# A change to a kernel

A Trainium2 kernel in raw Bass. Each change is traced through the code before it is run; then its result is given, and at the end why.

## The inputs

From the reference program:

~~~python
kernel_name = 'mk_gnn_resnorm_d2_gnn_r8_3b9643'
~~~

The reference program's inputs, by name, type and shape:

~~~text
x: float32 [6250, 48]
src: int32 [200000]
dst: int32 [200000]
edge_attr_40: float32 [200000, 40]
edge_weight: float32 [200000]
node_type_119: int32 [6250]
node_vec: float32 [6250]
L0_gnn_Wq: float32 [4, 48, 48]
L0_gnn_gq: float32 [4, 48]
L0_gnn_bq: float32 [4, 48]
L0_gnn_Wk: float32 [4, 48, 48]
L0_gnn_gk: float32 [4, 48]
L0_gnn_bk: float32 [4, 48]
L0_gnn_Wm: float32 [4, 48, 48]
L0_gnn_Wu: float32 [4, 96, 48]
L0_gnn_go: float32 [4, 48]
L0_gnn_bo: float32 [4, 48]
L0_gnn_F1W: float32 [40, 48]
L0_gnn_F1b: float32 [48]
L0_gnn_F2W: float32 [48, 48]
L0_gnn_F2b: float32 [48]
L0_gnn_gn: float32 [48]
L0_gnn_bn: float32 [48]
L0_gnn_emb: float32 [119, 32]
L0_gnn_adapt: float32 [32, 32]
~~~

## The kernel

This version passes the check below. Parts that the changes do not touch are left out, as marked.

~~~python
import concourse.bass as bass
import numpy as np
from concourse import mybir
from contextlib import ExitStack, contextmanager
F32 = mybir.dt.float32
BF16 = mybir.dt.bfloat16
F16 = mybir.dt.float16
I32 = mybir.dt.int32
ALU = mybir.AluOpType
ACT = mybir.ActivationFunctionType
AX = mybir.AxisListType.X
P = 128
N = 6250
E = 200000
H = 48
RBF = 40
LAYERS = 4
G = 32
NELEM = 119
STEPS = 5
RING = 0.2
ALPHA = 0.8
HI = -(-N // P)
NP = HI * P
ADJR = 3
NB = 4
GA = 25
TURNS = HI // ADJR
assert TURNS * ADJR == HI - 1
LASTN = N - (HI - 1) * P
GRP = 8
KE = -(-E // (P * GRP)) * GRP
NG = KE // GRP
PADS = P * KE - E
RECR = 4
assert NG % RECR == 0
T = KE + HI - 1
TG = T // GRP
assert TG * GRP == T
RK = 4
BODIES = TG // RK
LEFT = TG - RK * BODIES
assert LEFT == 2
CHB = 4
CHUNKS = -(-T // P)
assert CHB * RK * GRP == P and (CHUNKS - 1) * CHB <= BODIES
TP = CHUNKS * P
PARS = 16 * 17
REC = RBF + H + 3
W0 = H + G + 1
W1 = H + 1
WK = 2 * H + 2
QW = 3 * H
UPG = 5
UL = TG * UPG
UC = -(-UL // P)
assert LAYERS * UL >= HI * HI + T - HI
UVN = 4 * 1056
CW = -(-HI * HI // P)
UPAD = P * CW - HI * HI
assert (LAYERS - 1) * UL + UC * P + 2 * UPAD <= UVN
PART = 16.0
assert P * T < PART * 2 ** 16
BIG = 1e30
NT = [(a, min(a + 3, HI)) for a in range(0, HI, 3)]
NNT = len(NT)
def done(eng, ins, signal, value):
    ins.then_inc(signal, 1)
    eng.wait_ge(signal, value)
class Steps:
    def __init__(self, eng, signal):
        self.eng, self.sem, self.base, self.k = eng, signal, 0, 0
    def __call__(self, ins):
        self.k += 1
        ins.then_inc(self.sem, 1)
        self.eng.wait_ge(self.sem, self.base + self.k)
    def start(self, ins):
        self.k += 1
        ins.then_inc(self.sem, 1)
        return self.k
    def after(self, k):
        self.eng.wait_ge(self.sem, self.base + k)
    @contextmanager
    def loop(self, n, per):
        base, k = self.base, self.k
        with self.eng.Fori(0, n) as i:
            self.base, self.k = base + k + i * per, 0
            yield i
            assert self.k == per, (self.k, per)
        self.base, self.k = base, k + n * per
def bc(ap, axis, n):
    a = ap.unsqueeze(axis)
    shape = list(a.shape)
    shape[axis] = n
    return a.to_broadcast(shape)
def build(nc, io, out):
    ctx = ExitStack()
    with ctx:
        def sem(name):
            return ctx.enter_context(nc.semaphore(name))
        def dram(name, shape, dt=F32):
            return nc.dram_tensor(name, shape, dt, kind="Internal").ap()
        def sbx(c):
            return lambda name, shape, dt=F32: c.enter_context(nc.sbuf_tensor(name, shape, dt))
# ... lines 105 to 148 left out
        mult = sb("mult", [P, HI])
# ... lines 150 to 225 left out
        lay = ExitStack()
        sbl = sbx(lay)
        ARENA = HI * (3 * H + WK)
        arena = sbl("arena", [P, ARENA])
        def part_of(lo, n):
            return arena[:, lo:lo + n]
        qkm = part_of(0, HI * 3 * H).rearrange("p (h c) -> p h c", c=3 * H)
        kt = part_of(HI * 3 * H, HI * WK).rearrange("p (h c) -> p h c", c=WK)
        Gk = part_of(0, RK * GRP * WK).rearrange("p (r s c) -> p r s c", r=RK, s=GRP)
        G0 = part_of(0, RK * GRP * W0).rearrange("p (r s c) -> p r s c", r=RK, s=GRP)
        at = RK * GRP * WK
        Qx = part_of(at, RK * GRP * QW // 2).bitcast(BF16).rearrange("p (r s c) -> p r s c", r=RK, s=GRP)
        at += RK * GRP * QW // 2
        prod = part_of(at, GRP * H).rearrange("p (s c) -> p s c", c=H)
        at += GRP * H
        xw = part_of(at, GRP * W1).rearrange("p (s c) -> p s c", c=W1)
        at += GRP * W1
        xr = part_of(at, GRP * W1).rearrange("p (s c) -> p s c", c=W1)
        at += GRP * W1
        xb = part_of(at, 3 * GRP * W1).bitcast(BF16).rearrange("p (q k s c) -> p q k s c", q=2, k=3, s=GRP)
        at += 3 * GRP * W1
        sA = part_of(at, HI * W1).rearrange("p (h c) -> p h c", c=W1)
        recL = part_of(at, RK * GRP * REC).rearrange("p (r s c) -> p r s c", r=RK, s=GRP)
        assert at + max(HI * W1, RK * GRP * REC) <= ARENA
        edT = part_of(0, TP)
        edB = [part_of(2048 * (k + 1), 2048).rearrange("p (c e) -> p c e", e=2 * P) for k in range(2)]
        UW = UC * P
        ui, uj, uf, ut, uJ = (part_of(UW * k, UW) for k in range(5))
        ust = part_of(5 * UW, 2 * UW).rearrange("p (c e) -> p c e", e=2 * P)
        assert 7 * UW <= ARENA and TP <= 2048 and 3 * 2048 <= ARENA
        att = sbl("att", [P, RK, GRP, RBF])
        oh4 = sbl("oh4", [P, RK, GRP, P], BF16)
        oh4T = sbl("oh4T", [P, RK, GRP, P], BF16)
        srcT = sbl("srcT", [P, TP])
        uvb = sbl("uvb", [P, UW])
        keepU = sbl("keepU", [P, UW])
# ... lines 262 to 269 left out
        cmul = sbl("cmul", [P, GRP])
        S = sbl("S", [P, 2, GRP])
# ... lines 272 to 276 left out
        NM = sbl("NM", [P, 2, GRP], BF16)
        D = sbl("D", [P, 2, 2 * GRP])
        Ex = sbl("Ex", [P, 2, 2 * GRP])
# ... lines 280 to 286 left out
        wide = [ctx.enter_context(nc.psum_tensor(f"wide{i}", [P, 1024], F32)) for i in range(2)]
        bank = [ctx.enter_context(nc.psum_tensor(f"bank{i}", [P, 512], F32)) for i in range(4)]
        class s:
# ... lines 290 to 306 left out
            dve_step = sem("dve_step")
# ... lines 308 to 310 left out
            e_mm = sem("e_mm")
            ed_T = sem("ed_T")
            ed_cp = sem("ed_cp")
            ed_out = sem("ed_out")
            ed_ready = sem("ed_ready")
            emb_g = sem("emb_g")
            exp_ready = sem("exp_ready")
            g_ready = sem("g_ready")
            gk_free = sem("gk_free")
            gk_in = [sem(f"gk_in{c}") for c in range(RK)]
            go = sem("go")
            h_all = sem("h_all")
            h_mm = sem("h_mm")
            h_oh = sem("h_oh")
            h_ready = sem("h_ready")
            hi_ready = sem("hi_ready")
            iota = sem("iota")
            k_ready = sem("k_ready")
            keys = sem("keys")
            ld = [sem(f"ld{c}") for c in range(RK)]
            lists_ready = sem("lists_ready")
            lo_ready = sem("lo_ready")
            m_T = sem("m_T")
            m_aT = sem("m_aT")
            m_f1 = sem("m_f1")
            m_f2 = sem("m_f2")
            m_hid = sem("m_hid")
            m_split = sem("m_split")
            mid_ready = sem("mid_ready")
            mult_ready = sem("mult_ready")
            nodes = sem("nodes")
            null = sem("null")
            oh_out = [sem(f"oh_out{c}") for c in range(RK)]
            oh_ready = sem("oh_ready")
            ot_cp = sem("ot_cp")
            p_T = sem("p_T")
            p_Tc = sem("p_Tc")
            p_done = sem("p_done")
            p_mm = sem("p_mm")
            par = sem("par")
            pe_agg = sem("pe_agg")
            pe_m = sem("pe_m")
            pe_ot = sem("pe_ot")
            pe_q = sem("pe_q")
            pe_sT = sem("pe_sT")
            pe_sel = sem("pe_sel")
            pe_u = sem("pe_u")
            pre_mm = sem("pre_mm")
            prop_T = sem("prop_T")
            prop_cp = sem("prop_cp")
            prop_mm = sem("prop_mm")
            q_g = sem("q_g")
            q_ready = sem("q_ready")
            q_w = sem("q_w")
            qi_ld = sem("qi_ld")
            qx_ld = [sem(f"qx_ld{c}") for c in range(RK)]
            px_ready = sem("px_ready")
            r_ready = sem("r_ready")
            rec_fill = sem("rec_fill")
            rec_gate = sem("rec_gate")
            rec_in = [sem(f"rec_in{k}") for k in range(RECR)]
            rec_ld = [sem(f"rec_ld{c}") for c in range(RK)]
            rec_out = [sem(f"rec_out{k}") for k in range(RECR)]
            result = sem("result")
            rk_T = sem("rk_T")
            rk_cnt = sem("rk_cnt")
            rk_cp = sem("rk_cp")
            rk_eq = sem("rk_eq")
            rk_eqm = sem("rk_eqm")
            rk_g = sem("rk_g")
            rk_oh = sem("rk_oh")
            rk_sel = sem("rk_sel")
            run_ready = sem("run_ready")
# ... lines 384 to 387 left out
            st_out = [sem(f"st_out{q}") for q in range(2)]
            st_ready = sem("st_ready")
            std_ready = sem("std_ready")
            stored = sem("stored")
# ... lines 392 to 409 left out
            x_ready = sem("x_ready")
            xp_ready = sem("xp_ready")
# ... lines 412 to 429 left out
        HG = HI * GRP
        uses = [BODIES + (1 if c < LEFT else 0) for c in range(RK)]
        def by_node(ap):
            return ap[1:NP + 1].rearrange("(h p) c -> p h c", p=P)
        def flat(ap):
            return ap.rearrange("p s c -> p (s c)")
        def load_edges(eng, tile, src, signal):
            eng.dma_start(tile[0:P - 1, :], src[0:(P - 1) * KE].rearrange("(p t) -> p t", t=KE)).then_inc(signal, 16)
            eng.dma_start(tile[P - 1:P, :], src[E - KE:E].unsqueeze(0)).then_inc(signal, 16)
        def load_nodes(eng, tile, src, signal):
            spec = "(h p) c -> p h c" if len(src.shape) == 2 else "(h p) -> p h"
            eng.dma_start(tile[:, 0:HI - 1], src[0:(HI - 1) * P].rearrange(spec, p=P),
                          allow_slow_non_contiguous=len(src.shape) == 1).then_inc(signal, 16)
            eng.dma_start(tile[0:LASTN, HI - 1:HI], src[(HI - 1) * P:N].unsqueeze(1)).then_inc(signal, 16)
        @block.sync
        def _(sp):
# ... lines 446 to 464 left out
            for n, t in lnn.items():
                sp.dma_start(t[:, :, :], io["L0_gnn_" + n].unsqueeze(0).unsqueeze(0).to_broadcast([P, 1, H])).then_inc(s.par, 16)
            sp.dma_start(tab0[0:1, :], zero[0:1, 0:W0]).then_inc(s.null, 16)
            sp.dma_start(stD[P * T:P * T + 1, :], zero[0:1, 0:W1]).then_inc(s.null, 16)
            sp.dma_start(tabK[0:1, :], nullK[:, :]).then_inc(s.null, 16)
            def load_rec(b, g):
                cols = bass.ds(GRP * g, GRP)
                for lo, hi in ((0, 112), (112, P - 1)):
                    sp.dma_start(rec[lo:hi, b, :, 0:RBF], ea_v[lo:hi, cols, :]).then_inc(s.rec_in[b], 16)
                sp.dma_start(rec[P - 1:P, b, :, 0:RBF], ea_l[:, cols, :]).then_inc(s.rec_in[b], 16)
# ... lines 475 to 481 left out
            sp.wait_ge(s.tiles_ready, 1)
            sp.dma_start(tileD.rearrange("(c p) a -> p (c a)", p=P), tci[:, :], allow_slow_non_contiguous=True).then_inc(s.tile_out, 16)
            sp.wait_ge(s.tile_out, 16)
            sp.dma_start(irow[:, :], tileD[0:T].rearrange("t a -> a t").to_broadcast([P, T])).then_inc(s.tile_ld, 16)
            def next_tiles(k):
                sp.dma_start(qst[:, :], tileD[bass.ds(P * k, P), :]).then_inc(s.qi_ld, 16)
# ... lines 488 to 496 left out
            for b in range(RECR):
                sp.wait_ge(s.rec_out[b], 16 * GRP * (NG // RECR))
            def blocks_out(ps, k):
                sp.wait_ge(s.q_g, 16 * CHUNKS * ps + 16 * k + 16)
                sp.sem_inc(s.go, 1)
                sp.dma_start(Qexp[bass.ds(P * k, P), :], stage).then_inc(s.q_w, 16)
                next_tiles(k + 1)
            def load_q(ps, i, c, k):
                sp.wait_ge(s.q_w, 16 * CHUNKS * ps + 16 * k + 16)
                sp.sem_inc(s.go, 1)
                sp.dma_start(Qx[:, c, :, :], Qexp[bass.ds(GRP * (RK * i + c), GRP), :].rearrange("t (p c) -> p t c", p=P)).then_inc(s.qx_ld[c], 16)
            def load_l0(i, c):
                sp.dma_start(flat(recL[:, c, :, :]), rec_v[:, bass.ds(GRP * REC * (RK * i + c), GRP * REC)]).then_inc(s.rec_ld[c], 16)
            def l0_beat(i, c, k):
                sp.wait_ge(s.x_ready, RK * i + c + 1)
                sp.wait_ge(s.oh_out[c], 48 * i + 48)
                sp.sem_inc(s.go, 1)
                load_l0(i + 1, c)
                load_q(0, i + 1, c, k)
# ... lines 516 to 535 left out
            sp.wait_ge(s.umarked, 16 * 2 * CW)
            sp.dma_start(tslot[:, :], udest[0:LAYERS * UL].rearrange("(i q) a -> q (i a)", q=UPG), allow_slow_non_contiguous=True).then_inc(s.dest_ld, 16)
            for c in range(RK):
                sp.wait_ge(s.oh_out[c], 48 * uses[c])
            sp.wait_ge(s.slots_ready, 1)
            with sp.Fori(0, LAYERS) as L:
                def load_ring(i, c):
                    tiles = GRP * (RK * i + c)
                    sp.dma_start(flat(att[:, c, :, :]), att_v[:, bass.ds(RBF * tiles, GRP * RBF)]).then_inc(s.ld[c], 16)
                    sp.dma_start(flat(oh4[:, c, :, :]), ohD[:, bass.ds(P * tiles, GRP * P)]).then_inc(s.ld[c], 16)
                    sp.dma_start(flat(oh4T[:, c, :, :]), ohTD[:, bass.ds(P * tiles, GRP * P)]).then_inc(s.ld[c], 16)
                def counts_out(i, c):
                    q = c % 2
                    for j in range(UPG):
                        slot = sp.value_load(tslot[j:j + 1, bass.ds(TG * L + RK * i + c, 1)], min_val=0, max_val=NP * HI + 2 * UPG)
                        if j == 0:
                            sp.wait_ge(s.cnt_done, TG * L + RK * i + c + 2)
                        sp.dma_start(adj[bass.ds(slot, P, HI), :], acc[:, UPG * q + j, :]).then_inc(s.cnt_out[q], 16)
                def beat(i, c, k):
                    if k is not None:
                        sp.wait_ge(s.pe_agg, TG * L + TG + RK * i + c)
                        sp.sem_inc(s.go, 1)
                        n = (c + RK - 1) // RK
                        load_ring(i + n, (c + RK - 1) % RK)
                        load_q(L + 1, i + n, (c + RK - 1) % RK, k)
                    counts_out(i, c)
                sp.wait_ge(s.pe_agg, TG * L + TG)
                sp.sem_inc(s.go, 1)
                sp.dma_start(uvb[:, :], uval[bass.ds(UL * L, UW), :].rearrange("u a -> a u").to_broadcast([P, UW])).then_inc(s.uv_ld, 16)
# ... lines 565 to 589 left out
                def row(i, k):
                    sp.wait_ge(s.adj_used, HI * L + ADJR * i + k % ADJR + 1)
                    sp.dma_start(adjr[:, k, :], adj_v[bass.ds(ADJR * i + k % ADJR, 1), :, :].rearrange("i p c -> p (i c)")).then_inc(s.adj_in[k], 16)
# ... lines 593 to 601 left out
        def _(pool):
# ... lines 603 to 616 left out
            with pool.Fori(0, NG // RECR) as i:
                for b in range(RECR):
# ... lines 619 to 621 left out
                    for j in range(GRP):
                        pool.indirect_dma_start(recS[:, :], bass.IndirectOffsetOnAxis(pst[:, b, j:j + 1], 0),
                                                rec[:, b, j, :], None).then_inc(s.rec_out[b], 16)
            def blocks(ps, k):
                pool.wait_ge(s.qi_ld, 16 * CHUNKS * ps + 16 * k + 16)
                if not (isinstance(ps, int) and isinstance(k, int)):
                    pool.wait_ge(s.q_w, 16 * CHUNKS * ps + 16 * k)
                pool.sem_inc(s.go, 1)
                pool.indirect_dma_start(stage, None, tabQ[:, :], bass.IndirectOffsetOnAxis(qst[:, 0:1], 0)).then_inc(s.q_g, 16)
            def l0_beat(i, c):
                pool.wait_ge(s.rec_ld[c], 16 * i + 16)
                pool.sem_inc(s.go, 1)
                for j in range(GRP):
                    pool.indirect_dma_start(G0[:, c, j, :], None, tab0[:, :],
                                            bass.IndirectOffsetOnAxis(recLi[:, c, j, REC - 2:REC - 1], 0)).then_inc(s.gk_in[c], 16)
            def picks(ps):
                for q in range(2):
                    pool.wait_ge(s.st_out[q], 1 + 8 * TG * ps + 8 * TG)
                pool.sem_inc(s.go, 1)
                for hi in range(HI):
                    pool.indirect_dma_start(sA[:, hi, :], None, stD[:, :],
                                            bass.IndirectOffsetOnAxis(lasti[:, hi:hi + 1], 0)).then_inc(s.st_g, 16)
            def groups(ps, beat):
                blocks(ps, 0)
                with pool.Fori(0, CHUNKS - 1) as k:
                    for m in range(CHB):
                        for c in range(RK):
                            beat(CHB * k + m, c)
                        if m == 0:
                            blocks(ps, k + 1)
                for i in range(CHB * (CHUNKS - 1), BODIES + 1):
                    for c in range(RK):
                        if RK * i + c < TG:
                            beat(i, c)
# ... lines 656 to 660 left out
                def beat(i, c):
                    pool.wait_ge(s.gk_free, (TG + RK) * L + RK * i + c + 1)
                    pool.sem_inc(s.go, 1)
                    for j in range(GRP):
                        pool.indirect_dma_start(Gk[:, c, j, :], None, tabK[:, :],
                                                bass.IndirectOffsetOnAxis(stg[:, c, j:j + 1], 0)).then_inc(s.gk_in[c], 16)
# ... lines 667 to 677 left out
        def _(act):
# ... lines 679 to 684 left out
            act.dma_start(recS.rearrange("(p r) c -> p (r c)", p=P).rearrange("p (a z) -> p a z", z=T),
                          bc(zero[:, :], 1, REC)).then_inc(s.zeroed, 16)
            act.wait_ge(s.dist_ready, 1)
            done(act, nc.scalar.activation(cw[:, :], cw[:, :], ACT.Sin, bias=halfpi[:, 0:1], scale=-float(np.pi) / 6.0), s.acts_ready, 1)
# ... lines 689 to 692 left out
            for g, (lo, hi) in enumerate(NT):
                act.wait_ge(s.e_T, g + 1)
                nc.scalar.copy(ebT[:, 0:(hi - lo) * P], bank[1][0:G, 0:(hi - lo) * P]).then_inc(s.e_Tc, 1)
                act.wait_ge(s.e_mm, g + 1)
                nc.scalar.copy(t0[:, lo:hi, H:H + G], bank[0][:, 0:(hi - lo) * G].rearrange("p (j c) -> p j c", c=G)).then_inc(s.e_done, 1)
            with act.Fori(0, NG // RECR) as i:
                for b in range(RECR):
                    g, o = RECR * i + b, b % 2
                    act.wait_ge(s.rk_T, g + 1)
                    nc.scalar.copy(flat(ohtb[o][:, :, :]), bank[3][:, :].bitcast(BF16)[0:HI, :]).then_inc(s.rk_cp, 1)
                    nc.scalar.mul(flat(oht16[o][:, :, :]), bank[3][:, :].bitcast(BF16)[0:HI, :], PART).then_inc(s.rk_cp, 1)
                    for m in range(2):
                        act.wait_ge(s.m_T, 2 * g + m + 1)
                        nc.scalar.copy(aT[m][:, :], bank[m][0:RBF, :]).then_inc(s.m_aT, 1)
                    for m in range(2):
                        act.wait_ge(s.m_f1, 2 * g + m + 1)
                        nc.scalar.activation(hid[m][0:H, :], wide[1][0:H, 512 * m:512 * m + 512], ACT.Silu, bias=f1b[:, 0:1]).then_inc(s.m_hid, 1)
                    for m in range(2):
                        act.wait_ge(s.m_f2, 2 * g + m + 1)
                        nc.scalar.copy(rec[:, b, 4 * m:4 * m + 4, RBF:RBF + H], bank[m][:, 0:4 * H].rearrange("p (j c) -> p j c", c=H)).then_inc(s.rec_gate, 1)
            def state_out(ps, i, c):
                q, g = c % 2, RK * i + c
                act.wait_ge(s.st_ready, TG * ps + g + 1)
                act.dma_start(st_v[:, bass.ds(GRP * W1 * g, GRP * W1)], flat(st[:, q, :, :])).then_inc(s.st_out[q], 16)
            def turned_out(i, c):
                g = RK * i + c
                act.wait_ge(s.pe_ot, g + 1)
                nc.scalar.copy(flat(oh4T[:, c, :, :]), turned).then_inc(s.ot_cp, 1)
                act.dma_start(ohD[:, bass.ds(GRP * P * g, GRP * P)], flat(oh4[:, c, :, :])).then_inc(s.oh_out[c], 16)
                act.dma_start(att_v[:, bass.ds(GRP * RBF * g, GRP * RBF)].rearrange("p (s c) -> p s c", c=RBF), recL[:, c, :, 0:RBF]).then_inc(s.oh_out[c], 16)
                act.wait_ge(s.ot_cp, g + 1)
                act.dma_start(ohTD[:, bass.ds(GRP * P * g, GRP * P)], flat(oh4T[:, c, :, :])).then_inc(s.oh_out[c], 16)
            def parts(ready, hi_at, c):
                q = c % 2
                act.wait_ge(ready, hi_at)
                nc.scalar.copy(flat(xb[:, q, 0, :, :]), flat(xw)).then_inc(s.hi_ready, 1)
            def middle(at, c):
                act.wait_ge(s.r_ready, at)
                nc.scalar.copy(flat(xb[:, c % 2, 1, :, :]), flat(xr)).then_inc(s.mid_ready, 1)
            def l0_beat(i, c):
                parts(s.x_ready, RK * i + c + 1, c)
                n = (c + 1) // RK
                if not (isinstance(i, int) and RK * i + c + 1 >= TG):
                    turned_out(i + n, (c + 1) % RK)
                middle(RK * i + c + 1, c)
                if not (isinstance(i, int) and RK * i + c == 0):
                    state_out(0, i if c else i - 1, (c - 1) % RK)
            turned_out(0, 0)
            for c in range(RK):
                l0_beat(0, c)
            with act.Fori(0, BODIES - 1) as i:
                for c in range(RK):
                    l0_beat(i + 1, c)
            for c in range(LEFT):
                l0_beat(BODIES, c)
            state_out(0, BODIES, LEFT - 1)
            def root(n):
                act.wait_ge(s.var_ready, n)
                done(act, nc.scalar.activation(n2[:, :], n1[:, :], ACT.Sqrt, bias=epsc[:, 0:1], scale=1.0 / H), s.std_ready, n)
            root(1)
            with act.Fori(0, LAYERS) as L:
                for g, (lo, hi) in enumerate(NT):
                    act.wait_ge(s.p_T, NNT * L + g + 1)
                    if g >= 2:
                        act.wait_ge(s.p_mm, NNT * L + g - 1)
                    nc.scalar.copy(hT[0:H, g % 2, 0:(hi - lo) * P], bank[g % 2][0:H, 0:(hi - lo) * P]).then_inc(s.p_Tc, 1)
                root(3 * L + 2)
                root(3 * L + 3)
                def beat(i, c):
                    w, q = TG * L + RK * i + c, c % 2
                    act.wait_ge(s.pe_sT, w + 1)
                    nc.scalar.copy(sT[:, :], bank[2][0:2 * GRP, 0:P // 2].bitcast(BF16)).then_inc(s.sT_ready, 1)
                    act.wait_ge(s.d_ready, w + 1)
                    nc.scalar.activation(Ex[:, q, :], D[:, q, :], ACT.Exp).then_inc(s.exp_ready, 1)
                    parts(s.xp_ready, w + 1, c)
                    middle(w + TG + 1, c)
                    if not (isinstance(i, int) and RK * i + c == 0):
                        state_out(L + 1, i if c else i - 1, (c - 1) % RK)
                for c in range(RK):
                    beat(0, c)
                with act.Fori(0, BODIES - 1) as i:
                    for c in range(RK):
                        beat(i + 1, c)
                for c in range(LEFT):
                    beat(BODIES, c)
                state_out(L + 1, BODIES, LEFT - 1)
                for g, (lo, hi) in enumerate(NT):
                    act.wait_ge(s.u_T, NNT * L + g + 1)
                    if g >= 2:
                        act.wait_ge(s.u_mm, NNT * L + g - 1)
                    nc.scalar.copy(hT[:, g % 2, 0:(hi - lo) * P], bank[g % 2][0:2 * H, 0:(hi - lo) * P]).then_inc(s.u_Tc, 1)
                root(3 * L + 4)
            root(3 * LAYERS + 2)
            with act.Fori(0, STEPS) as L:
                act.wait_ge(s.g_ready, L + 1)
                def take(i, k):
                    act.wait_ge(s.adj_used, HI * L + ADJR * i + k % ADJR + 1)
                    nc.scalar.copy(blk[:, k, :], t1[:, bass.ds(ADJR * i + k % ADJR, 1), :].rearrange("p i c -> p (i c)")).then_inc(s.blk_ready, 1)
                with act.Fori(0, TURNS) as i:
                    for k in range(ADJR):
# ... lines 793 to 795 left out
                for q in range(len(prop)):
                    n = min(NB, GA - NB * q) * P
                    m = 64 + H if NB * q < HI - GA else H
                    nc.scalar.copy(sums[0:m, q * NB * P:q * NB * P + n], prop[q][0:m, 0:n]).then_inc(s.prop_cp, 1)
            root(3 * LAYERS + 3)
        @block.tensor
        def _(pe):
# ... lines 803 to 815 left out
            for k in (1, 2):
                nc.tensor.matmul(bank[k][:, 0:HI], zb[:, 0:P], zb[:, 0:HI], start=False, stop=True).then_inc(s.h_all, 1)
            pe.wait_ge(s.cnt_ready, 1)
            nc.tensor.matmul(bank[3][:, 0:HI], tlb[:, :], triu[0:HI, 0:HI], start=True, stop=True)
            nc.tensor.matmul(bank[3][:, 64:64 + HI], tlb[:, :], triui[0:HI, 0:HI], start=True, stop=True)
            nc.tensor.matmul(bank[0][0:HI, 0:2], triu[0:HI, 0:HI], cs[:, 0:2], start=True, stop=True).then_inc(s.pre_mm, 1)
            pe.wait_ge(s.cnt_ready, 2)
            nc.tensor.matmul(bank[0][0:HI, 2:4], triu[0:HI, 0:HI], cs[:, 2:4], start=True, stop=True).then_inc(s.pre_mm, 1)
            pe.wait_ge(s.run_ready, 1)
            pe.wait_ge(s.par, PARS)
# ... lines 826 to 839 left out
            def turn(b, g):
                pe.wait_ge(s.rk_oh, g + 1)
                pe.sem_inc(s.go, 1)
                for j in range(GRP):
                    last = nc.tensor.transpose(bank[3][:, :].bitcast(BF16)[0:HI, j * P:(j + 1) * P], ohh[b][:, 0, j, :], identb[:, :])
                last.then_inc(s.rk_T, 1)
            turn(0, 0)
            with pe.Fori(0, NG // RECR) as i:
                for b in range(RECR):
# ... lines 849 to 867 left out
                    for m in range(2):
                        pe.wait_ge(s.m_aT, 2 * g + m + 1)
                        pe.sem_inc(s.go, 1)
                        nc.tensor.matmul(wide[1][0:H, 512 * m:512 * m + 512], f1w[:, :], aT[m][:, :], start=True, stop=True).then_inc(s.m_f1, 1)
                    pe.wait_ge(s.rk_eqm, g + 1)
                    pe.sem_inc(s.go, 1)
                    for j in range(GRP):
                        at = bank[2][:, j * HI:(j + 1) * HI]
                        nc.tensor.matmul(at, eqm[:, j, :], ohh[o][:, 1, j, :], start=True, stop=False)
                        nc.tensor.matmul(at, oht16[o][:, j, :], runhi[:, j, :], start=False, stop=False)
                        last = nc.tensor.matmul(at, ohtb[o][:, j, :], runlo[:, j, :], start=False, stop=True)
                    last.then_inc(s.rk_g, 1)
                    turn(1 - o, g + 1)
                    for m in range(2):
                        pe.wait_ge(s.m_hid, 2 * g + m + 1)
                        pe.sem_inc(s.go, 1)
                        for j in range(4):
                            last = nc.tensor.matmul(bank[m][:, j * H:(j + 1) * H], hid[m][:, j * P:(j + 1) * P], f2w[:, :], start=True, stop=True)
                        last.then_inc(s.m_f2, 1)
            def turn_oh(i, c):
                pe.wait_ge(s.oh_ready, RK * i + c + 1)
                pe.sem_inc(s.go, 1)
                for j in range(GRP):
                    last = nc.tensor.transpose(turned[:, j * P:(j + 1) * P], oh4[:, c, j, :], identb[:, :])
                last.then_inc(s.pe_ot, 1)
            def spread(c, n):
                for j in range(GRP):
                    for k in range(3):
                        last = nc.tensor.matmul(bank[c % 2][:, j * H:j * H + n], oh4T[:, c, j, :], Qx[:, c, j, k * H:k * H + n], start=k == 0, stop=k == 2)
                last.then_inc(s.pe_q, 1)
            def gather_up(ps, i, c):
                q = c % 2
                pe.wait_ge(s.lo_ready, TG * ps + RK * i + c + 1)
                pe.sem_inc(s.go, 1)
                for j in range(GRP):
                    for k in range(3):
                        last = nc.tensor.matmul(bank[3][:, j * W1:(j + 1) * W1], oh4[:, c, j, :], xb[:, q, k, j, :], start=k == 0, stop=k == 2)
                last.then_inc(s.pe_agg, 1)
            def l0_spread(i, c):
                pe.wait_ge(s.ot_cp, RK * i + c + 1)
                pe.wait_ge(s.qx_ld[c], 16 * i + 16)
                pe.sem_inc(s.go, 1)
                spread(c, G)
            def l0_beat(i, c):
                n = (c + 1) // RK
                if not (isinstance(i, int) and RK * i + c + 1 >= TG):
                    turn_oh(i + n, (c + 1) % RK)
                    l0_spread(i + n, (c + 1) % RK)
                gather_up(0, i, c)
            turn_oh(0, 0)
            l0_spread(0, 0)
            with pe.Fori(0, BODIES) as i:
                for c in range(RK):
                    l0_beat(i, c)
            for c in range(LEFT):
                l0_beat(BODIES, c)
            pe.wait_ge(s.ed_ready, 1)
            for k in range(2):
                lo, hi = (0, 8) if k == 0 else (8, CHUNKS)
                if k:
                    pe.wait_ge(s.ed_cp, 2)
                for w in range(lo, hi):
                    nc.tensor.transpose(wide[0][:, (w - lo) * P:(w - lo + 1) * P], edT[:, w * P:(w + 1) * P], ident[:, :])
                    last = nc.tensor.transpose(wide[1][:, (w - lo) * P:(w - lo + 1) * P], srcT[:, w * P:(w + 1) * P], ident[:, :])
                last.then_inc(s.ed_T, 1)
            with pe.Fori(0, LAYERS) as L:
                pe.wait_ge(s.ug, 16 * UC * L + 16 * UC)
                pe.sem_inc(s.go, 1)
                for k in range(UC):
# ... lines 937 to 940 left out
                def turn_p(g):
                    lo, hi = NT[g]
                    for j in range(lo, hi):
                        last = nc.tensor.transpose(bank[g % 2][0:H, (j - lo) * P:(j - lo + 1) * P], h[:, j, :], ident[:, :])
                    last.then_inc(s.p_T, 1)
# ... lines 946 to 958 left out
                def layer_spread(i, c):
                    pe.wait_ge(s.ld[c], (48 * uses[c]) * L + 48 * i + 48)
                    pe.wait_ge(s.qx_ld[c], (16 * uses[c]) * L + 16 * uses[c] + 16 * i + 16)
                    pe.sem_inc(s.go, 1)
                    spread(c, H)
# ... lines 964 to 997 left out
                def turn_u(g):
                    lo, hi = NT[g]
                    for j in range(lo, hi):
                        last = nc.tensor.transpose(bank[g % 2][0:2 * H, (j - lo) * P:(j - lo + 1) * P], cat[:, j, :], ident[:, :])
                    last.then_inc(s.u_T, 1)
# ... lines 1003 to 1015 left out
            with pe.Fori(0, STEPS) as L:
# ... lines 1017 to 1021 left out
                def row(i, k):
                    pe.wait_ge(s.adj_in[k], 16 * TURNS * L + 16 * i + 16 if k < ADJR else 16 * L + 16)
                    pe.wait_ge(s.blk_ready, HI * L + ADJR * i + k % ADJR + 1)
                    pe.sem_inc(s.go, 1)
                    for q in range(len(prop)):
                        for side, (lo, hi) in enumerate(((0, GA), (GA, HI))):
                            a, b = lo + NB * q, min(lo + NB * q + NB, hi)
                            if a < b:
                                last = nc.tensor.matmul(prop[q][64 * side:64 * side + H, 0:(b - a) * P], blk[:, k, :],
                                                        adjr[:, k, a * P:b * P], start=False, stop=False)
                    last.then_inc(s.adj_used, 1)
# ... lines 1033 to 1048 left out
        def _(dve):
            v = Steps(dve, s.dve_step)
            V = nc.vector
            for x in (s.cnt_done, s.rk_sel):
                dve.sem_inc(x, 1)
            def tt(o, x, y, op):
                return V.tensor_tensor(o, x, y, op)
            def ts(o, x, a, b, op0, op1=None):
                return V.tensor_scalar(o, x, a, b, op0) if op1 is None else V.tensor_scalar(o, x, a, b, op0, op1)
            def stt(o, x, a, y, op0, op1):
                return V.scalar_tensor_tensor(o, x, a, y, op0, op1)
            def int_copy(o, i_):
                return V.tensor_scalar(o, i_, 0, None, ALU.add)
# ... lines 1062 to 1100 left out
            def one_hot(o, keys, i, n):
                return tt(o, bc(keys[:, bass.ds(GRP * i, GRP)], 2, n), bc(iotab[:, 0:n], 1, GRP), ALU.is_equal)
            def count_hot(g, b):
                one_hot(ohl[b][:, :, :], klo[1], g, P)
                one_hot(ohh[b][:, 0, :, :], khi[0], g, HI)
                one_hot(ohh[b][:, 1, :, :], khi[1], g, HI).then_inc(s.h_oh, 1)
# ... lines 1107 to 1161 left out
            def hots(b, g):
                one_hot(ohh[b][:, 0, :, :], khi[0], g, HI)
                one_hot(ohh[b][:, 1, :, :], khi[1], g, HI).then_inc(s.rk_oh, 1)
# ... lines 1165 to 1177 left out
            with v.loop(NG // RECR, RECR * (GRP + 8)) as i:
                for b in range(RECR):
# ... lines 1180 to 1186 left out
                    dve.wait_ge(s.rk_eq, g + 1)
                    tt(eqm[:, :, :], wide[0][:, :].rearrange("p (j e) -> p j e", e=P), bc(triu[:, :], 1, GRP), ALU.mult).then_inc(s.rk_eqm, 1)
                    hots(1 - o, g + 1)
                    v(V.tensor_copy(run[:, 0, :], run[:, GRP, :]))
# ... lines 1191 to 1219 left out
            def l0_hot(i, c):
                g = RK * i + c
                tiles = bass.ds(GRP * g, GRP)
                dve.wait_ge(s.rec_ld[c], 16 * i + 16)
                if not isinstance(i, int) or i:
                    dve.wait_ge(s.oh_out[c], 48 * i)
                tt(oh4[:, c, :, :], bc(recL[:, c, :, REC - 1], 2, P), bc(iota1[:, :], 1, GRP), ALU.is_equal).then_inc(s.oh_ready, 1)
                int_copy(idxT[:, tiles], recLi[:, c, :, REC - 2])
                ts(srcT[:, tiles], recL[:, c, :, REC - 1], 0.0, None, ALU.add)
            def state(ps, i, c, fade):
                g, q = RK * i + c, c % 2
                dve.wait_ge(s.pe_agg, TG * ps + g + 1)
                dve.wait_ge(s.st_out[q], 1 + 8 * TG * ps + 16 * (2 * i + c // 2))
                if not (isinstance(ps, int) and isinstance(g, int) and g == 0):
                    dve.wait_ge(s.st_ready, TG * ps + g)
                for j in range(GRP):
                    prev = st[:, q, j - 1, :] if j else st[:, 1 - q, GRP - 1, :]
                    last = stt(st[:, q, j, :], prev, fade(j), bank[3][:, j * W1:(j + 1) * W1], ALU.mult, ALU.add)
                    if j < GRP - 1:
                        v(last)
                last.then_inc(s.st_ready, 1)
            def l0_state(i, c):
                g = RK * i + c
                state(0, i, c, lambda j: keepT[:, bass.ds(GRP * g + j, 1)])
            def split_low(at, c):
                q = c % 2
                dve.wait_ge(s.hi_ready, at)
                stt(xr, xb[:, q, 0, :, :], -1.0, xw, ALU.mult, ALU.add).then_inc(s.r_ready, 1)
                dve.wait_ge(s.mid_ready, at)
                stt(xb[:, q, 2, :, :], xb[:, q, 1, :, :], -1.0, xr, ALU.mult, ALU.add).then_inc(s.lo_ready, 1)
            def before(i, c):
                return (i, c - 1) if c else (i - 1, RK - 1)
            def l0_beat(i, c):
                g = RK * i + c
                rg, g0 = recL[:, c, :, :], G0[:, c, :, :]
                bq = bank[c % 2][:, 0:GRP * H].rearrange("p (s c) -> p s c", c=H)
                dve.wait_ge(s.gk_in[c], 16 * GRP * i + 16 * GRP)
                dve.wait_ge(s.pe_q, g + 1)
                v(tt(prod[:, :, 0:G], g0[:, :, H:H + G], bq[:, :, 0:G], ALU.mult))
                v(V.tensor_reduce(s0[:, :], prod[:, :, 0:G], AX, ALU.add))
                v(tt(prod, rg[:, :, RBF:RBF + H], bc(s0[:, :], 2, H), ALU.add))
                k = v.start(tt(cmul[:, :], rg[:, :, REC - 3], g0[:, :, W0 - 1], ALU.mult))
                v(tt(prod, prod, g0[:, :, 0:H], ALU.mult))
                v.after(k)
                V.tensor_copy(xw[:, :, 0:1], g0[:, :, W0 - 1:W0])
                tt(xw[:, :, 1:W1], prod, bc(cmul[:, :], 2, H), ALU.mult).then_inc(s.x_ready, 1)
                if not (isinstance(i, int) and g + 1 >= TG):
                    l0_hot(i + (c + 1) // RK, (c + 1) % RK)
                if not (isinstance(i, int) and g == 0):
                    l0_state(*before(i, c))
                split_low(g + 1, c)
            l0_hot(0, 0)
            for c in range(RK):
                l0_beat(0, c)
            with v.loop(BODIES - 1, RK * (5 + GRP - 1)) as i:
                for c in range(RK):
                    l0_beat(i + 1, c)
            for c in range(LEFT):
                l0_beat(BODIES, c)
            l0_state(BODIES, LEFT - 1)
            done(dve, V.tensor_copy(edT, idxT), s.ed_ready, 1)
            for k in range(2):
                n = 8 if k == 0 else CHUNKS - 8
                dve.wait_ge(s.ed_T, k + 1)
                V.tensor_copy(edB[k][:, 0:n, 0:P], wide[0][:, 0:n * P].rearrange("p (c e) -> p c e", e=P)).then_inc(s.ed_cp, 1)
                V.tensor_copy(edB[k][:, 0:n, P:2 * P], wide[1][:, 0:n * P].rearrange("p (c e) -> p c e", e=P)).then_inc(s.ed_cp, 1)
# ... lines 1286 to 1312 left out
            def all_nodes(p):
                return p.to_broadcast([P, HI, H])
# ... lines 1315 to 1343 left out
                def par(n):
                    return all_nodes(lnp[n][:, bass.ds(L, 1), :])
# ... lines 1346 to 1363 left out
            def next_index(L, i, c):
                int_copy(stg[:, c, :], idxT[:, bass.ds(GRP * (RK * i + c), GRP)]).then_inc(s.gk_free, 1)
            def fade(L, i, c):
                state(L + 1, i, c, lambda j: Ex[:, c % 2, GRP + j:GRP + j + 1])
            def beat(L, i, c):
# ... lines 1369 to 1371 left out
                bq = bank[q][:, 0:GRP * H].rearrange("p (s c) -> p s c", c=H)
                dve.wait_ge(s.ld[c], (48 * uses[c]) * L + 48 * i + 48)
                dve.wait_ge(s.gk_in[c], (16 * GRP * uses[c]) * L + 16 * GRP * uses[c] + 16 * GRP * i + 16 * GRP)
                dve.wait_ge(s.pe_q, w + TG + 1)
                a = v.start(stt(prod[:, :, 0:RBF], att[:, c, :, :], 0.1, k[:, :, 0:RBF], ALU.mult, ALU.add))
# ... lines 1377 to 1381 left out
                v(V.tensor_copy(ss[:, 0:GRP], S[:, q, :]))
                stt(ss[:, GRP:2 * GRP], ss[:, 0:GRP], -1.0, S[:, q, :], ALU.mult, ALU.add).then_inc(s.s_split, 1)
                u = bass.ds(UPG * g, UPG)
                tt(ohs[:, :, :], bc(uS[:, u], 2, P), bc(iotab1[:, :], 1, UPG), ALU.is_equal)
                tt(ohd[:, :, :], bc(uD[:, u], 2, P), bc(iotab[:, :], 1, UPG), ALU.is_equal).then_inc(s.u_oh, 1)
                M = Mh[:, GRP * c + 1:GRP * c + GRP + 1]
                tiles = bass.ds(GRP * g, GRP)
# ... lines 1389 to 1393 left out
                v.after(a)
                stt(NM[:, 1, :], NM[:, 0, :], -1.0, M, ALU.mult, ALU.subtract).then_inc(s.m_split, 1)
                v.after(b)
                v.start(tt(D[:, q, GRP:], m8[:, :], M, ALU.subtract))
                if c == RK - 1:
                    v(V.tensor_copy(Mh[:, 0:1], Mh[:, RK * GRP:RK * GRP + 1]))
                dve.wait_ge(s.pe_u, w + 1)
                dve.wait_ge(s.cnt_out[q], 1 + (8 * UPG * TG) * L + 16 * UPG * (2 * i + c // 2))
                dve.wait_ge(s.cnt_done, 1 + w)
                for j in range(UPG):
                    prev = acc[:, UPG * q + j - 1, :] if j else acc[:, UPG * (1 - q) + UPG - 1, :]
                    last = stt(acc[:, UPG * q + j, :], prev, keepU[:, bass.ds(UPG * g + j, 1)], wide[1][:, j * P:(j + 1) * P], ALU.mult, ALU.add)
                    if j < UPG - 1:
                        v(last)
                last.then_inc(s.cnt_done, 1)
                dve.wait_ge(s.pe_m, w + 1)
                tt(D[:, q, 0:GRP], S[:, q, :], bank[2][:, 64:64 + GRP], ALU.add).then_inc(s.d_ready, 1)
                if not (isinstance(i, int) and g == 0):
                    fade(L, *before(i, c))
                dve.wait_ge(s.exp_ready, w + 1)
                tt(xw, k[:, :, H + 1:WK], bc(Ex[:, q, 0:GRP], 2, W1), ALU.mult).then_inc(s.xp_ready, 1)
                next_index(L, i + 1, c)
                split_low(w + TG + 1, c)
            def finish_layer(L):
                dve.wait_ge(s.st_g, (16 * HI) * L + 32 * HI)
                v(V.tensor_copy(cat[:, :, 0:H], h[:, :, :]))
                v(ts(n1[:, :], sA[:, :, 0], 1e-10, None, ALU.add))
                v(V.reciprocal(n4[:, :], n1[:, :]))
                done(dve, tt(cat[:, :, H:2 * H], sA[:, :, 1:W1], bc(n4[:, :], 2, H), ALU.mult), s.cat_ready, L + 1)
                for g, (lo, hi) in enumerate(NT):
                    dve.wait_ge(s.u_mm, NNT * L + g + 1)
                    z = bank[2 + g % 2][:, 0:(hi - lo) * H].rearrange("p (j c) -> p j c", c=H)
                    V.tensor_copy(t1[:, lo:hi, :], z).then_inc(s.u_done, 1)
                dve.wait_ge(s.u_done, NNT * L + NNT)
                v(stt(t1, t1, 0.01, t1, ALU.mult, ALU.max))
                v(tt(t1, t1, h[:, :, :], ALU.add))
                layer_norm(h[:, :, :], t1, 3 * L + 4, all_nodes(lnp["go"][:, bass.ds(L, 1), :]),
                           all_nodes(lnp["bo"][:, bass.ds(L, 1), :]), s.h_ready, L + 2)
            around = 184
            per = 11 + GRP - 1 + UPG - 1
            with v.loop(LAYERS, (BODIES - 1) * (RK * per + 1) + around) as L:
                layer(L)
                dve.sem_inc(s.go, 1)
# ... lines 1437 to 1458 left out
def kernel(**inputs):
# ... lines 1460 to 1463 left out
    for name, value in inputs.items():
        a = np.ascontiguousarray(value)
        arrays[f"in_{name}"] = a
        io[name] = nc.dram_tensor(f"in_{name}", a.shape, mybir.dt.from_np(a.dtype), kind="ExternalInput").ap()
    out = nc.dram_tensor("out_0", (N, H), F32, kind="ExternalOutput").ap()
# ... lines 1469 to 1472 left out
~~~

## The check

Each version is built for the chip and then run in the instruction-level simulator with its race detector on. The run must end, and the outputs must be finite and agree with the reference within bounds. A version can fail by a data race, a semaphore race, a deadlock, NaN or inf, wrong values, a read of memory that it has not written, or a refusal by the build. The simulator fills memory that was never written with NaN and refuses most reads of bytes that still belong to an earlier tile.

## Change 1, to the kernel above

~~~diff
--- before.py
+++ after.py
@@ -238,12 +238,10 @@
         at += RK * GRP * QW // 2
         prod = part_of(at, GRP * H).rearrange("p (s c) -> p s c", c=H)
         at += GRP * H
-        xw = part_of(at, GRP * W1).rearrange("p (s c) -> p s c", c=W1)
-        at += GRP * W1
-        xr = part_of(at, GRP * W1).rearrange("p (s c) -> p s c", c=W1)
-        at += GRP * W1
-        xb = part_of(at, 3 * GRP * W1).bitcast(BF16).rearrange("p (q k s c) -> p q k s c", q=2, k=3, s=GRP)
-        at += 3 * GRP * W1
+        xw = part_of(at, 2 * GRP * W1).rearrange("p (q s c) -> p q s c", q=2, s=GRP)
+        at += 2 * GRP * W1
+        ohf = part_of(at, GRP * P).rearrange("p (s e) -> p s e", e=P)
+        at += GRP * P
         sA = part_of(at, HI * W1).rearrange("p (h c) -> p h c", c=W1)
         recL = part_of(at, RK * GRP * REC).rearrange("p (r s c) -> p r s c", r=RK, s=GRP)
         assert at + max(HI * W1, RK * GRP * REC) <= ARENA
@@ -323,20 +321,18 @@
             h_mm = sem("h_mm")
             h_oh = sem("h_oh")
             h_ready = sem("h_ready")
-            hi_ready = sem("hi_ready")
             iota = sem("iota")
             k_ready = sem("k_ready")
             keys = sem("keys")
             ld = [sem(f"ld{c}") for c in range(RK)]
             lists_ready = sem("lists_ready")
-            lo_ready = sem("lo_ready")
+            ohf_ready = sem("ohf_ready")
             m_T = sem("m_T")
             m_aT = sem("m_aT")
             m_f1 = sem("m_f1")
             m_f2 = sem("m_f2")
             m_hid = sem("m_hid")
             m_split = sem("m_split")
-            mid_ready = sem("mid_ready")
             mult_ready = sem("mult_ready")
             nodes = sem("nodes")
             null = sem("null")
@@ -365,7 +361,6 @@
             qi_ld = sem("qi_ld")
             qx_ld = [sem(f"qx_ld{c}") for c in range(RK)]
             px_ready = sem("px_ready")
-            r_ready = sem("r_ready")
             rec_fill = sem("rec_fill")
             rec_gate = sem("rec_gate")
             rec_in = [sem(f"rec_in{k}") for k in range(RECR)]
@@ -722,19 +717,15 @@
                 act.dma_start(att_v[:, bass.ds(GRP * RBF * g, GRP * RBF)].rearrange("p (s c) -> p s c", c=RBF), recL[:, c, :, 0:RBF]).then_inc(s.oh_out[c], 16)
                 act.wait_ge(s.ot_cp, g + 1)
                 act.dma_start(ohTD[:, bass.ds(GRP * P * g, GRP * P)], flat(oh4T[:, c, :, :])).then_inc(s.oh_out[c], 16)
-            def parts(ready, hi_at, c):
-                q = c % 2
-                act.wait_ge(ready, hi_at)
-                nc.scalar.copy(flat(xb[:, q, 0, :, :]), flat(xw)).then_inc(s.hi_ready, 1)
-            def middle(at, c):
-                act.wait_ge(s.r_ready, at)
-                nc.scalar.copy(flat(xb[:, c % 2, 1, :, :]), flat(xr)).then_inc(s.mid_ready, 1)
+            def widen(ps, i, c):
+                if not (isinstance(ps, int) and isinstance(i, int) and RK * i + c == 0):
+                    act.wait_ge(s.pe_agg, TG * ps + RK * i + c)
+                nc.scalar.copy(flat(ohf[:, :, :]), flat(oh4[:, c, :, :])).then_inc(s.ohf_ready, 1)
             def l0_beat(i, c):
-                parts(s.x_ready, RK * i + c + 1, c)
+                widen(0, i, c)
                 n = (c + 1) // RK
                 if not (isinstance(i, int) and RK * i + c + 1 >= TG):
                     turned_out(i + n, (c + 1) % RK)
-                middle(RK * i + c + 1, c)
                 if not (isinstance(i, int) and RK * i + c == 0):
                     state_out(0, i if c else i - 1, (c - 1) % RK)
             turned_out(0, 0)
@@ -762,10 +753,10 @@
                     w, q = TG * L + RK * i + c, c % 2
                     act.wait_ge(s.pe_sT, w + 1)
                     nc.scalar.copy(sT[:, :], bank[2][0:2 * GRP, 0:P // 2].bitcast(BF16)).then_inc(s.sT_ready, 1)
+                    act.wait_ge(s.ld[c], (48 * uses[c]) * L + 48 * i + 48)
+                    widen(L + 1, i, c)
                     act.wait_ge(s.d_ready, w + 1)
                     nc.scalar.activation(Ex[:, q, :], D[:, q, :], ACT.Exp).then_inc(s.exp_ready, 1)
-                    parts(s.xp_ready, w + 1, c)
-                    middle(w + TG + 1, c)
                     if not (isinstance(i, int) and RK * i + c == 0):
                         state_out(L + 1, i if c else i - 1, (c - 1) % RK)
                 for c in range(RK):
@@ -896,12 +887,16 @@
                         last = nc.tensor.matmul(bank[c % 2][:, j * H:j * H + n], oh4T[:, c, j, :], Qx[:, c, j, k * H:k * H + n], start=k == 0, stop=k == 2)
                 last.then_inc(s.pe_q, 1)
             def gather_up(ps, i, c):
-                q = c % 2
-                pe.wait_ge(s.lo_ready, TG * ps + RK * i + c + 1)
+                pe.wait_ge(s.ohf_ready, TG * ps + RK * i + c + 1)
+                if isinstance(ps, int):
+                    pe.wait_ge(s.x_ready, RK * i + c + 1)
+                else:
+                    pe.wait_ge(s.xp_ready, TG * (ps - 1) + RK * i + c + 1)
+                if not (isinstance(ps, int) and isinstance(i, int) and RK * i + c == 0):
+                    pe.wait_ge(s.st_ready, TG * ps + RK * i + c)
                 pe.sem_inc(s.go, 1)
                 for j in range(GRP):
-                    for k in range(3):
-                        last = nc.tensor.matmul(bank[3][:, j * W1:(j + 1) * W1], oh4[:, c, j, :], xb[:, q, k, j, :], start=k == 0, stop=k == 2)
+                    last = nc.tensor.matmul(bank[3][:, j * W1:(j + 1) * W1], ohf[:, j, :], xw[:, c % 2, j, :], start=True, stop=True)
                 last.then_inc(s.pe_agg, 1)
             def l0_spread(i, c):
                 pe.wait_ge(s.ot_cp, RK * i + c + 1)
@@ -916,9 +911,11 @@
                 gather_up(0, i, c)
             turn_oh(0, 0)
             l0_spread(0, 0)
-            with pe.Fori(0, BODIES) as i:
+            for c in range(RK):
+                l0_beat(0, c)
+            with pe.Fori(0, BODIES - 1) as i:
                 for c in range(RK):
-                    l0_beat(i, c)
+                    l0_beat(i + 1, c)
             for c in range(LEFT):
                 l0_beat(BODIES, c)
             pe.wait_ge(s.ed_ready, 1)
@@ -1241,12 +1238,6 @@
             def l0_state(i, c):
                 g = RK * i + c
                 state(0, i, c, lambda j: keepT[:, bass.ds(GRP * g + j, 1)])
-            def split_low(at, c):
-                q = c % 2
-                dve.wait_ge(s.hi_ready, at)
-                stt(xr, xb[:, q, 0, :, :], -1.0, xw, ALU.mult, ALU.add).then_inc(s.r_ready, 1)
-                dve.wait_ge(s.mid_ready, at)
-                stt(xb[:, q, 2, :, :], xb[:, q, 1, :, :], -1.0, xr, ALU.mult, ALU.add).then_inc(s.lo_ready, 1)
             def before(i, c):
                 return (i, c - 1) if c else (i - 1, RK - 1)
             def l0_beat(i, c):
@@ -1261,13 +1252,12 @@
                 k = v.start(tt(cmul[:, :], rg[:, :, REC - 3], g0[:, :, W0 - 1], ALU.mult))
                 v(tt(prod, prod, g0[:, :, 0:H], ALU.mult))
                 v.after(k)
-                V.tensor_copy(xw[:, :, 0:1], g0[:, :, W0 - 1:W0])
-                tt(xw[:, :, 1:W1], prod, bc(cmul[:, :], 2, H), ALU.mult).then_inc(s.x_ready, 1)
+                V.tensor_copy(xw[:, c % 2, :, 0:1], g0[:, :, W0 - 1:W0])
+                tt(xw[:, c % 2, :, 1:W1], prod, bc(cmul[:, :], 2, H), ALU.mult).then_inc(s.x_ready, 1)
                 if not (isinstance(i, int) and g + 1 >= TG):
                     l0_hot(i + (c + 1) // RK, (c + 1) % RK)
                 if not (isinstance(i, int) and g == 0):
                     l0_state(*before(i, c))
-                split_low(g + 1, c)
             l0_hot(0, 0)
             for c in range(RK):
                 l0_beat(0, c)
@@ -1411,9 +1401,8 @@
                 if not (isinstance(i, int) and g == 0):
                     fade(L, *before(i, c))
                 dve.wait_ge(s.exp_ready, w + 1)
-                tt(xw, k[:, :, H + 1:WK], bc(Ex[:, q, 0:GRP], 2, W1), ALU.mult).then_inc(s.xp_ready, 1)
+                tt(xw[:, q, :, :], k[:, :, H + 1:WK], bc(Ex[:, q, 0:GRP], 2, W1), ALU.mult).then_inc(s.xp_ready, 1)
                 next_index(L, i + 1, c)
-                split_low(w + TG + 1, c)
             def finish_layer(L):
                 dve.wait_ge(s.st_g, (16 * HI) * L + 32 * HI)
                 v(V.tensor_copy(cat[:, :, 0:H], h[:, :, :]))
~~~

### Trace

1. Hunks in order.
- Arena: `xw` becomes two slots of GRP*W1; `xr` and `xb` go; fp32 `ohf` of GRP*P arrives; `sA` and `recL` shift.
- Semaphores: `hi_ready`, `lo_ready`, `mid_ready`, `r_ready` go; `ohf_ready` comes.
- ScalarE: `parts` and `middle` become `widen`, copying `oh4[:, c]` to `ohf`, in layer 0 and in the layer beat after the `sT` copy, behind `ld[c]`.
- TensorE: `gather_up` waits `ohf_ready`, `x_ready` or `xp_ready`, and `st_ready`; one fp32 matmul per j into `bank[3]`. Its layer-0 loop has its first trip peeled.
- VectorE: `split_low` goes; `xw` is written in slot c%2.

2. Constants. KE=1568, NG=196, T=1616, TG=202, BODIES=50, LEFT=2, CHUNKS=13, W1=49, WK=98, REC=91, ARENA=49*242=11858 words. Gk takes 3136, Qx 2304 (to 5440), prod 384 (to 5824), xw 784 (to 6608), ohf 1024 (to 7632). recL needs 2912, ending at 10544; sA needs 2401. The assertion holds, and the arena's size does not change.

3. Operands. `ohf[:, j, :]` is fp32 [128,128], `xw[:, c % 2, j, :]` fp32 [128,49], the output fp32 [128,49] at columns up to 392 of a 512-column bank. Both SBUF operands are fp32. Does `start=True` on every j harm another j? The Trainium skill's PSUM page says first_mm clears bits, not data, and each j is a complete group, so the eight results stay. The bf16-to-fp32 copy of 0/1 is exact. The three-part sum rebuilt the same fp32 value, so the values match up to rounding.

4. Who writes `oh4` before `widen` reads it? In layer 0, `turned_out(0, 0)` waits `pe_ot` 1, which TensorE raises after `oh_ready` 1. For beat g, `turned_out` of g ran in ScalarE beat g-1. In the layers, `act.wait_ge(s.ld[c], (48 * uses[c]) * L + 48 * i + 48)` covers all three ring DMAs. L=0, c=0, i=0 waits 48; L=1, c=0 waits 51*48+48; c=3 has 50 uses. These agree with VectorE's own wait.

5. Can `oh4[:, c]` be overwritten while ScalarE reads? In layer 0, VectorE writes slot c for g+4 in beat g+3, after `l0_state` of g+1 waited `pe_agg` g+2. Gather g waited `ohf_ready` g+1, so widen g had completed. In a layer, SP reloads slot (g-1)%4 after `pe_agg` TG*L+TG+g, and that is gather g-1's completion. Closed.

6. Single `ohf`. widen(g) waits `pe_agg` TG*ps+g, that is gather g-1 complete; g=0, ps=0 skips it with no earlier reader. Layer L=0, g=0 waits 202, the last layer-0 gather. `gather_up` waits `ohf_ready` TG*ps+g+1: 1, 102 for g=101, 202, then 203. Each beat gives one increment, so counts match.

7. Double `xw`. Beat g writes slot g%2; its last reader is gather g-2. In beat g-1 VectorE ran state g-2, which waits `pe_agg` g-1. Since RK is 4, c%2 keeps alternating across bodies. At layer-0's end `l0_state(BODIES, LEFT - 1)` waits 202. For the layers the write follows `fade` of g-1, stronger still. The end-of-layer fade lies in left-out lines (layer). The untouched state sequence is its business, and `gather_up`'s `st_ready` TG*ps wait needs it too.

8. `bank[3]` reuse: does the new gather overwrite sums still being read? `lo_ready` used to follow the previous state. Now TensorE waits `st_ready` TG*ps+g, raised by the last stt of state g-1; the earlier seven were waited through `v(last)`. g=1 waits 1, g=201 waits 201, layer beat 0 waits 202. Node-update reads of `bank[3]` (`u_done`) precede the current `xp_ready` in VectorE's order. `xp_ready` at `TG * (ps - 1) + g + 1` with ps=L+1 equals w+1, matching one increment per beat.

9. Layer-0 cycle? TensorE beat g: turn g+1 needs `oh_ready` g+2, which VectorE gives after `x_ready` g+1 without needing gather g. Spread g+1 needs `ot_cp` g+2; ScalarE gives it after widen g, which needs gather g-1, already issued. Gather g needs state g-1, which needs `pe_agg` g. Every edge points back. The last beat, g=201, skips the turn on all three engines. The peeled trip uses i=0, then i+1 over 49 trips, then LEFT: still 202 gathers.

10. Layer cycle? ScalarE sends `sT_ready` before widen w waits for gather w-1. Gather w-1 needs `xp_ready` w, from `exp_ready` w, issued in ScalarE's previous beat, and state w-2. TensorE's beat is left out; whether gather w-1 ends beat w-1 or sits inside beat w behind `sT_ready`, ScalarE has already supplied what it needs. No cycle either way.

11. Arena aliasing: `ohf` at 6608..7632 crosses the tail of `qkm` (to 7056) and head of `kt`. Could ScalarE overwrite them before the table DMAs read them? widen stands after `act.wait_ge(s.pe_sT, w + 1)`. The transpose consumes the split which VectorE makes after `gk_in[c]` and `pe_q`, hence after `tabK` and Qx data exist. The `pe_sT` producer's wait on `s_split` is among the left-out lines. `sA` starts exactly at 7632, so `picks` does not touch `ohf`. In layer 0, widen 0 comes after `rec_ld[0]` through `oh_ready` and `pe_ot`.

12. Waits removed with `split_low`. On VectorE they also proved the xw multiply finished before `prod` and `cmul` are rewritten. From g=1, the state's `v` waits come after that multiply. For g=0 to 1, `pe_q` 2 needs `ot_cp` 2, `oh_ready` 2, issued after the multiply. `D` of w-2 is covered by `exp_ready`; `Ex` reuse by a later `d_ready`; `sT` reuse by `d_ready` w, after VectorE waited `pe_m` w. `split_low` held no `v` calls, so `RK * (5 + GRP - 1)` and `per` still count right.

13. Semaphore exactness. `pe_agg` cannot pass widen's value, since gather g needs `ohf_ready` g+1. `st_ready` cannot pass gather's value, since state g needs gather g. The next `ld[c]` load needs `pe_agg` after widen. Each of these has one ordered source per step.

14. Weighing: no fault was found. The riskiest access is `widen` writing the single `ohf` over old `qkm`/`kt` bytes while TensorE may still read the previous group. `act.wait_ge(s.pe_agg, TG * ps + RK * i + c)` closes the reader side and the `pe_sT` wait the alias side. The residue is in the unprinted layer lines. The forecast is a pass.

Verdict before the run: it passes the check (chance of passing: 86 in 100).

### Result

The version passed the check. It also gave the right result on a Trainium2 chip.

## Why change 1 passed

A near version failed with a data race:

~~~text
PsumBankConflict: PSUM bank conflict (core 0): PE WRITE(bank3) and the earlier DVE READ(bank3) both use PSUM bank 7, partitions 0-31, and nothing orders them: the earlier instruction is DVE instruction #5234 and engine PE is only synchronized with DVE instructions through #5224.
[cut]
~~~

From that version to this one:

~~~diff
--- before.py
+++ after.py
@@ -893,4 +893,6 @@
                 else:
                     pe.wait_ge(s.xp_ready, TG * (ps - 1) + RK * i + c + 1)
+                if not (isinstance(ps, int) and isinstance(i, int) and RK * i + c == 0):
+                    pe.wait_ge(s.st_ready, TG * ps + RK * i + c)
                 pe.sem_inc(s.go, 1)
                 for j in range(GRP):
@@ -910,7 +912,9 @@
             turn_oh(0, 0)
             l0_spread(0, 0)
-            with pe.Fori(0, BODIES) as i:
+            for c in range(RK):
+                l0_beat(0, c)
+            with pe.Fori(0, BODIES - 1) as i:
                 for c in range(RK):
-                    l0_beat(i, c)
+                    l0_beat(i + 1, c)
             for c in range(LEFT):
                 l0_beat(BODIES, c)
~~~

The easiest break is the reuse of `bank[3]`. The removed `split_low` ran after `l0_state(*before(i, c))`, so its `lo_ready` also told TensorE that the previous state's reads were over. The replacement `x_ready` does not: in `l0_beat` it fires before `l0_state`. Gather g could then write `bank[3]` while VectorE still reads group g-1's sums.

The line `pe.wait_ge(s.st_ready, TG * ps + RK * i + c)` restores the order. At g=1 it waits 1, at g=201 it waits 201. The last `stt` of each state raises `st_ready`, and the seven before it are waited through `v(last)`.

The near version lacks this wait. Its message gives the rule: a PE write and an earlier DVE read of one PSUM bank, with PE synchronized only through #5224 and the read at #5234. The skill's PSUM page agrees that such a pair in one bank and quadrant collides. The pair is likely a layer-0 gather against the previous group's state `stt`. In the layers `xp_ready` is issued after `fade`, so the layer-0 path is the exposed one.

The single `ohf` holds through `act.wait_ge(s.pe_agg, ...)`, and the two `xw` slots through the state's own `pe_agg` wait.

The trace in hindsight. The forecast was right. Step 8 decided it: it asked about `bank[3]`, saw that `lo_ready` had followed the state, and closed it with `st_ready`. Step 14 ranks `widen` as the riskiest access; the near run shows the `bank[3]` overwrite failing once its wait is missing.

Step 13 is false where it says "Each of these has one ordered source per step": `load_ring` adds three separate 16s to `ld[c]`, and the DMA page orders none of them. The full count of 48 per load makes that safe.

Steps 7, 10 and 11 rested partly on left-out lines: the end of a layer, TensorE's layer beat and the producer of `pe_sT`. The pass settles those doubts for the simulator, and the reported chip run gave the right result.

To carry over. When a multi-step handoff before a matmul is removed, check whether its last semaphore also proved that the previous PSUM result had been read, and whether the new operand-ready semaphore fires before those reads.
